# A change to a kernel

A Trainium2 kernel in Tile for eight cores. Each change is traced through the code before it is run; then its result is given, and at the end why.

## The inputs

From the reference program:

~~~python
kernel_name = 'mk_prb_d1_jaxref_r4_431418'
~~~

The reference program's inputs, by name, type and shape, before any split over the cores:

~~~text
L0_attn_hidden_states: bfloat16 [8, 512, 512]
L0_attn_w_q: bfloat16 [512, 512]
L0_attn_w_kv: bfloat16 [64, 512]
L0_attn_w_proj: bfloat16 [512, 512]
L0_attn_b_proj: bfloat16 [512]
L0_ffn_gate_w: bfloat16 [32, 512]
L0_ffn_gate_bias: bfloat16 [32]
L0_ffn_fc1_w: bfloat16 [256, 512]
L0_ffn_fc2_w: bfloat16 [512, 256]
L0_ffn_w1: bfloat16 [32, 256, 256]
L0_ffn_w2: bfloat16 [32, 256, 256]
L0_ffn_shared_up_w: bfloat16 [1024, 512]
L0_ffn_shared_down_w: bfloat16 [512, 1024]
~~~

## The kernel

This version passes the check below.

~~~python
import numpy as np
import ml_dtypes
import concourse.tile as tile
import concourse.bass as bass
from concourse import mybir
from concourse.dve_ops import TENSOR_MUL_SAT, TENSOR_TENSOR_REDUCE_ADD_MIN
from concourse.libnrt import (PhysicalAddress, get_dma_mask_from_physical,
                              logical_to_physical_core_id)
F32 = mybir.dt.float32
BF = mybir.dt.bfloat16
FP16 = mybir.dt.float16
U16 = mybir.dt.uint16
U32 = mybir.dt.uint32
I32 = mybir.dt.int32
AF = mybir.ActivationFunctionType
ALU = mybir.AluOpType
AX = mybir.AxisListType
NBF = ml_dtypes.bfloat16
def input_shard_spec():
    return {"L0_attn_hidden_states": (("core_a", "core_b", "hbm"), None, None)}
def _tables():
    d = 32
    inv = 1.0 / 10000.0 ** (np.arange(0, d, 2, dtype=np.float32) / d)
    t = np.arange(512, dtype=np.float32)
    fr = np.einsum("i,j->ij", t, inv)
    fr = np.concatenate([fr, fr], -1)
    sb = (np.arange(0, d, 2, dtype=np.float32) + 0.4 * d) / (1.4 * d)
    pw = (t - 256) / 128
    sc = sb[None, :] ** pw[:, None]
    sc = np.concatenate([sc, sc], -1)
    sgn = np.concatenate([-np.ones(16), np.ones(16)])[None, :]
    cq, sq = np.cos(fr) * sc, np.sin(fr) * sc * sgn
    ck, sk = np.cos(fr) / sc / 32, np.sin(fr) / sc / 32 * sgn
    tb = np.stack([cq, sq, ck, sk], 1)
    return np.ascontiguousarray(
        tb.reshape(4, 128, 4, 32).transpose(1, 0, 2, 3)).astype(np.float32)
def kernel(tc, ins, outs):
    nc = tc.nc
    x = ins["L0_attn_hidden_states"][0]
    W = {k[3:]: v for k, v in ins.items()}
    of = outs[0].rearrange("b s f -> (b s) f")
    E = mybir.EngineType
    p_ = np.arange(128)
    cb = np.zeros((128, 768), np.float32)
    cb[:, 0:128] = np.eye(128)
    cb[:, 128:256] = p_[:, None] < p_[None, :]
    cb[:, 640:768] = np.triu(np.full((128, 128), -1e30), 1)
    ch = np.zeros((128, 184), np.float16)
    ch[:, 0:16] = np.arange(16)
    ch[:, 16:48] = np.arange(32) - 32
    ch[:, 48:176] = (p_[:, None] % 16 == p_[None, :] % 16)
    ch[:, 176:184] = (p_[:, None] // 16 == np.arange(8)[None, :])
    tb_ = _tables().reshape(128, 512).astype(NBF)
    c16_d = nc.inline_tensor(np.concatenate([cb.astype(NBF).view(np.uint16), tb_.view(np.uint16),
                                             ch.view(np.uint16)], 1), "c16_c")
    cf = np.zeros((128, 4 + 512), np.float32)
    cf[:, 0:4] = p_[:, None] + 128 * np.arange(4)[None, :]
    cf[:, 4:] = _tables().reshape(128, 512)
    cf_d = nc.inline_tensor(cf, "cf_c")
    with tc.sbuf_pool(name="s", bufs=1) as sp, tc.psum_pool(name="pa", bufs=1) as pa:
        def T(shape, dt, name, bufs=1, tag=None):
            return sp.tile(shape, dt, name=name, bufs=bufs, tag=tag or name)
        def PS(name, shape=(128, 512), dt=F32, tag="mm", bufs=None, pool=pa):
            bufs = bufs or {"mm": 2}.get(tag, 1)
            return pool.tile(list(shape), dt, name=name, tag=tag, bufs=bufs)
        man = tc.manual_schedule(engines={E.PE, E.Activation, E.DVE, E.SP, E.Pool})
        man.__enter__()
        def tload(dst, src):
            return nc.sync.dma_start_transpose(out=dst, in_=src)
        def loadT(name, src, cols, **kw):
            t = T([128, cols // 128, src.shape[0]], BF, name, **kw)
            tload(t[:], src)
            return t
        xs = T([128, 4, 512], BF, "xs")
        for b in range(4):
            (nc.sync if b < 2 else nc.scalar).dma_start(out=xs[:, b, :], in_=x[b * 128:(b + 1) * 128, :])
        xT = loadT("xT", x, 512, tag="b4")
        gT = loadT("gT", W["ffn_gate_w"][:, :], 512)
        cct = T([128, 1464], U16, "cct")
        nc.sync.dma_start(out=cct[:], in_=c16_d[:, :])
        cbt = cct[:, 0:768].bitcast(BF)
        tabh = cct[:, 768:1280].bitcast(BF).rearrange("p (b k d) -> p b k d", b=4, k=4)
        cht = cct[:, 1280:1464].bitcast(FP16)
        idn, tri = cbt[:, 0:128], cbt[:, 128:256]
        gbias = T([128, 32], BF, "gbias")
        nc.scalar.dma_start(out=gbias[:],
                            in_=W["ffn_gate_bias"].rearrange("(o e) -> o e", o=1).broadcast_to([128, 32]))
        ones = T([128, 128], BF, "ones")
        nc.vector.memset(ones[:], 1.0)
        warm = T([128, 1], F32, "warm")
        nc.vector.memset(warm[:], 1.0)
        epst = T([128, 2], F32, "epst")
        nc.vector.memset(epst[:, 0:1], 1e-5)
        nc.vector.memset(epst[:, 1:2], 1e-30)
        nc.scalar.preload_act_table_set("natural_log_exp_and_others")
        wkvT = loadT("wkvT", W["attn_w_kv"][:, :], 512)
        cft = T([128, 516], F32, "cft")
        nc.sync.dma_start(out=cft[:], in_=cf_d[:, :])
        tab = cft[:, 4:516].rearrange("p (b k d) -> p b k d", b=4, k=4)
        wqT = loadT("wqT", W["attn_w_q"][:, :], 512)
        fc1T = loadT("fc1T", W["ffn_fc1_w"][:, :], 512)
        upT = loadT("upT", W["ffn_shared_up_w"][:, :], 512)
        w1f = W["ffn_w1"].rearrange("e i l -> (e i) l")
        w2f = W["ffn_w2"].rearrange("e l i -> (e l) i")
        w1T = [[T([128, 2, 1024], BF, f"w1T{g}{i}") for i in range(2)] for g in range(4)]
        w2T = [[T([128, 2, 1024], BF, f"w2T{g}{i}") for i in range(2)] for g in range(4)]
        downT = T([128, 8, 512], BF, "downT", 1, "upT")
        fc2T = T([128, 2, 512], BF, "fc2T", 1, "fc1T")
        bpr = T([128, 512], BF, "bpr")
        def wload():
            for g in range(4):
                for i in range(2):
                    r0 = g * 2048 + i * 1024
                    yield tload(w1T[g][i][:], w1f[r0:r0 + 1024, :])
                    yield tload(w2T[g][i][:], w2f[r0:r0 + 1024, :])
                if g == 1:
                    yield nc.sync.dma_start(out=bpr[:], in_=W["attn_b_proj"].rearrange("(o e) -> o e", o=1)
                                            .broadcast_to([128, 512]))
                    yield tload(downT[:, 0:4, :], W["ffn_shared_down_w"][:, 0:512])
                    yield tload(downT[:, 4:8, :], W["ffn_shared_down_w"][:, 512:1024])
            yield tload(projT[:], W["attn_w_proj"][:, :])
            yield tload(fc2T[:], W["ffn_fc2_w"][:, :])
        wl = wload()
        def wnext(n):
            for _ in range(n):
                next(wl, None)
        wnext(3)
        gsc = T([128, 4, 8], F32, "gsc")
        nc.gpsimd.memset(gsc[:], -1e30)
        g2 = T([128, 4, 8], F32, "g2")
        nc.gpsimd.memset(g2[:], 3e38)
        idx = T([128, 136], U16, "idx")
        nc.gpsimd.memset(idx[:, 128:136], 0)
        idw = T([128, 40], U16, "idw")
        nc.gpsimd.memset(idw[:, 32:40], 0)
        sw = T([128, 2, 4, 128], BF, "sw")
        nc.gpsimd.memset(sw[:], 0.0)
        swT = T([128, 512, 2], BF, "swT")
        cidx = T([128, 4, 40], U16, "cidx")
        nc.gpsimd.memset(cidx[:], 0)
        vaug = T([128, 4, 33], BF, "vaug")
        nc.gpsimd.memset(vaug[:, :, 32:33], 1.0)
        yg = [T([128, 516, 2], BF, f"yg{g}") for g in range(4)]
        for g in range(4):
            nc.gpsimd.memset(yg[g][:], 0.0)
        st = T([128, 4, 6], F32, "st")
        mv = T([128, 4, 2], F32, "mv")
        rs = T([128, 4], F32, "rs")
        xn = T([128, 4, 512], BF, "xn", 1, "xnon")
        xnT = T([128, 4, 512], BF, "xnT")
        for b in range(4):
            nc.vector.bn_stats(out=st[:, b, :], in_=xs[:, b, :])
            nc.vector.bn_aggr(out=mv[:, b, :], in_=st[:, b, :])
        nc.scalar.activation(rs[:], mv[:, :, 1], AF.Ln, bias=epst[:, 0:1])
        nc.scalar.activation(rs[:], rs[:], AF.Exp, scale=-0.5)
        nb = T([128, 4], F32, "nb")
        nc.vector.scalar_tensor_tensor(nb[:], mv[:, :, 0], -1.0, rs[:], op0=ALU.mult, op1=ALU.mult)
        pb1_cm = tc.psum_pool(name="pb1", bufs=1)
        pb1 = pb1_cm.__enter__()
        GA = lambda name, shape, dt=F32: PS(name, shape, dt, tag="ga", bufs=2, pool=pb1)
        pg = GA("pg", (128, 5, 32))
        for c in range(4):
            nc.tensor.matmul(pg[:, 4, :], lhsT=ones[:], rhs=gT[:, c, :], start=(c == 0), stop=False,
                             skip_group_check=True)
        for b in range(4):
            for c in range(4):
                nc.tensor.matmul(pg[:, b, :], lhsT=xT[:, c, b * 128:(b + 1) * 128], rhs=gT[:, c, :],
                                 start=False, stop=(b == 3 and c == 3), skip_group_check=True)
        bce = lambda ap: ap.unsqueeze(2).broadcast_to([128, 4, 32])
        lg = T([128, 4, 32], F32, "lg")
        gs = T([128, 32], F32, "gs")
        tmp = T([128, 4, 32], F32, "tmpg")
        sg = T([128, 4, 32], F32, "sg")
        def normv(b):
            if b < 2:
                nc.scalar.activation(xn[:, b, :], xs[:, b, :], AF.Identity, bias=nb[:, b:b + 1], scale=rs[:, b:b + 1])
            else:
                nc.vector.tensor_scalar(xn[:, b, :], xs[:, b, :], mv[:, b, 0:1], rs[:, b:b + 1],
                                        op0=ALU.subtract, op1=ALU.mult)
        def norm(b):
            if b < 2:
                normv(b)
            pt = PS(f"xt{b}", (128, 4, 128), BF, tag="q", bufs=2, pool=pb1)
            for c in range(4):
                nc.tensor.transpose(pt[:, c, :], xn[:, b, c * 128:(c + 1) * 128], idn)
            return pt
        xt = {}
        for b in (2, 3):
            normv(b)
        for b in range(2):
            xt[b] = norm(b)
        nc.vector.tensor_copy(gs[:], pg[:, 4, :])
        nc.vector.tensor_tensor(tmp[:], gs[:].unsqueeze(1).broadcast_to([128, 4, 32]), bce(mv[:, :, 0]), ALU.mult)
        nc.vector.tensor_tensor(lg[:], pg[:, 0:4, :], tmp[:], ALU.subtract)
        nc.vector.tensor_tensor(lg[:], lg[:], bce(rs[:]), ALU.mult)
        nc.scalar.activation(sg[:], lg[:], AF.Exp, scale=-1.0)
        for b in range(4):
            if b > 1:
                xt[b] = norm(b)
            nc.scalar.copy(xnT[:, :, b * 128:(b + 1) * 128], xt[b][:])
        nc.vector.tensor_scalar(sg[:], sg[:], 1.0, None, op0=ALU.add)
        nc.vector.reciprocal(sg[:], sg[:])
        sb = T([128, 4, 32], F32, "sb")
        nc.vector.tensor_tensor(sb[:], sg[:], gbias[:].unsqueeze(1).broadcast_to([128, 4, 32]), ALU.add)
        hs = T([128, 8, 512], BF, "hs")
        upp = {}
        def up(i, tag, ev=True):
            p = upp[i] = PS(f"up{i}", tag=tag, pool=pa if tag != "pp" else psp)
            for c in range(4):
                nc.tensor.matmul(p[:], lhsT=upT[:, c, i * 128:(i + 1) * 128], rhs=xnT[:, c, :],
                                 start=(c == 0), stop=(c == 3))
            if ev:
                up_out(i)
        def up_out(i):
            p = upp[i]
            if i > 5:
                nc.vector.tensor_scalar(hs[:, i, :], p[:], 0.0, None, op0=ALU.max)
            else:
                nc.scalar.activation(hs[:, i, :], p[:], AF.Relu)
        def sq(i, dve):
            if dve:
                nc.vector.tensor_tensor(hs[:, i, :], hs[:, i, :], hs[:, i, :], ALU.mult)
            else:
                nc.scalar.activation(hs[:, i, :], hs[:, i, :], AF.Square)
        pk = PS("pk", (128, 4, 64), tag="mm")
        for b in range(4):
            for c in range(4):
                nc.tensor.matmul(pk[:, b, :], lhsT=xnT[:, c, b * 128:(b + 1) * 128], rhs=wkvT[:, c, :],
                                 start=(b == 0 and c == 0), stop=(b == 3 and c == 3), skip_group_check=True)
        kf = T([128, 4, 32], F32, "kf")
        nc.scalar.copy(kf[:], pk[:, :, 0:32])
        nc.scalar.copy(vaug[:, :, 0:32], pk[:, :, 32:64])
        pq, qf = {}, {}
        def qproj(b):
            pq[b] = PS(f"pq{b}", tag="q", pool=pb1, bufs=2)
            for c in range(4):
                nc.tensor.matmul(pq[b][:], lhsT=xnT[:, c, b * 128:(b + 1) * 128], rhs=wqT[:, c, :],
                                 start=(c == 0), stop=(c == 3))
            tag = "pb" if b in (0, 3) else "pT"
            qf[b] = T([128, 16, 32], BF if b < 3 else F32, f"qf{b}", 3, tag)
            nc.scalar.copy(qf[b][:].rearrange("p h d -> p (h d)"), pq[b][:])
        qproj(0)
        t8 = T([128, 16, 8], F32, "t8")
        for i in range(16):
            nc.vector.max(t8[:, i, :], sb[:, i // 4, (i % 4) * 8:(i % 4) * 8 + 8])
        t8v = t8[:].rearrange("p (b g) k -> p b g k", b=4)
        nc.vector.tensor_tensor(gsc[:, :, 0:4], t8v[:, :, :, 0], t8v[:, :, :, 1], ALU.add)
        g8 = T([128, 4, 8], F32, "g8")
        for b in range(4):
            nc.vector.max(g8[:, b, :], gsc[:, b, :])
        nc.vector.tensor_copy(g2[:, :, 0:2], g8[:, :, 0:2])
        gm = T([128, 4, 8], F32, "gm")
        for b in range(4):
            nc.vector.match_replace(gm[:, b, :], g2[:, b, :], gsc[:, b, :], -2e30)
        sel = T([128, 4, 4], BF, "sel")
        nc.vector.tensor_scalar(sel[:], gm[:, :, 0:4], -2e30, None, op0=ALU.is_equal)
        pr = GA("pr", (128, 5, 4))
        nc.tensor.matmul(pr[:, 0:4, :], lhsT=tri, rhs=sel[:], start=True, stop=False, skip_group_check=True)
        for b in range(3):
            nc.tensor.matmul(pr[:, b + 1:4, :], lhsT=ones[:],
                             rhs=sel[:, b:b + 1, :].broadcast_to([128, 3 - b, 4]),
                             start=False, stop=False, skip_group_check=True)
        for b in range(4):
            nc.tensor.matmul(pr[:, 4, :], lhsT=ones[:], rhs=sel[:, b, :], start=False, stop=(b == 3),
                             skip_group_check=True)
        qproj(3)
        xlp = T([128, 512, 2], BF, "xlp")
        def xlat(l):
            p = PS(f"xl{l}", tag=f"y{l}")
            for c in range(4):
                nc.tensor.matmul(p[:], lhsT=fc1T[:, c, l * 128:(l + 1) * 128], rhs=xnT[:, c, :],
                                 start=(c == 0), stop=(c == 3))
            nc.scalar.copy(xlp[:, :, l], p[:])
        xlat(0)
        qkT = T([128, 4, 5, 128], BF, "qkT")
        qk = [T([128, 640], BF, f"qk{b}") for b in range(4)]
        k1 = T([128, 2, 4, 32], F32, "k1", 3, "h")
        pl = nc.gpsimd
        pl.tensor_tensor(k1[:, 0], kf[:], tab[:, :, 2, :], ALU.mult)
        pl.tensor_tensor(k1[:, 1, :, 0:16], kf[:, :, 16:32], tab[:, :, 3, 0:16], ALU.mult)
        pl.tensor_tensor(k1[:, 1, :, 16:32], kf[:, :, 0:16], tab[:, :, 3, 16:32], ALU.mult)
        for b in range(4):
            pl.tensor_tensor(qk[b][:, 512:640].rearrange("p (j d) -> p j d", j=4),
                             k1[:, 0, b:b + 1, :].broadcast_to([128, 4, 32]),
                             k1[:, 1, b:b + 1, :].broadcast_to([128, 4, 32]), ALU.add)
        def rotary_ops(b, eng):
            dt, tb = (BF, tabh) if b < 3 else (F32, tab)
            q1 = T([128, 16, 32], dt, f"q1{b}", 3, "t")
            q2 = T([128, 16, 32], dt, f"q2{b}", 3, "h")
            pv = qf[b]
            bc = lambda k, lo, hi: tb[:, b, k, lo:hi].unsqueeze(1).broadcast_to([128, 16, hi - lo])
            yield eng.tensor_tensor(q1[:], pv[:], bc(0, 0, 32), ALU.mult)
            yield eng.tensor_tensor(q2[:, :, 0:16], pv[:, :, 16:32], bc(1, 0, 16), ALU.mult)
            yield eng.tensor_tensor(q2[:, :, 16:32], pv[:, :, 0:16], bc(1, 16, 32), ALU.mult)
            yield eng.tensor_tensor(qk[b][:, 0:512].rearrange("p (h d) -> p h d", d=32), q1[:], q2[:], ALU.add)
        def rotary(b, eng):
            for _ in rotary_ops(b, eng):
                pass
        def flip(b):
            tload(qkT[:, b], qk[b][:])
        rotary(3, nc.gpsimd)
        regs, shp, py, hh = {}, {}, {}, {}
        def load_counts(*engines):
            for en in engines:
                _, regs[en] = nc.values_load_multi_w_load_instructions(
                    cnti[0:1, 0:4], engines=[en], min_val=1, max_val=512,
                    skip_runtime_bounds_check_because="counts of 512 tokens, at least 1")
        def shapes():
            for g in range(4):
                n_pe, n_act, n_dve = regs[E.PE][g], regs[E.Activation][g], regs[E.DVE][g]
                sp1, sp2 = nc.tensor.shape_register(2 * g), nc.tensor.shape_register(2 * g + 1)
                nc.tensor.move_shape([sp1, sp2], [[(1, n_pe)], [(2, n_pe)]])
                sa1, sa2, sa3 = (nc.scalar.shape_register(3 * g + i) for i in range(3))
                nc.scalar.move_shape([sa1, sa2, sa3], [[(1, n_act), (512, 2)], [(1, n_act)], [(2, n_act)]])
                sv = (nc.vector.shape_register(2 * g), nc.vector.shape_register(2 * g + 1))
                nc.vector.move_shape(list(sv), [[(1, n_dve)], [(2, n_dve)]])
                shp[g] = (sp1, sp2, sa1, sa2, sa3, sv)
        msb = T([128, 4, 32], F32, "msb")
        gneg = T([128, 4, 4], F32, "gneg")
        v = T([128, 4, 4], F32, "v")
        m8 = T([128, 4, 8], F32, "m8")
        p16 = T([128, 4, 4], F32, "p16")
        c16 = T([128, 4, 4], F32, "c16")
        mk = T([128, 4, 32], F32, "mk")
        cw = T([128, 4, 32], F32, "cw")
        ws = T([128, 4], F32, "ws")
        b16 = T([128, 16, 32], FP16, "b16", 6, "swb")
        a16 = T([128, 16, 16], FP16, "a16")
        a16r = T([128, 16, 8, 16], FP16, "a16r", 3, "pT")
        nc.vector.tensor_scalar(gneg[:], gm[:, :, 0:4], -2e30, -1e30, op0=ALU.not_equal, op1=ALU.mult)
        nc.vector.tensor_tensor(msb[:].rearrange("p b (g k) -> p b g k", g=4),
                                sb[:].rearrange("p b (g k) -> p b g k", g=4),
                                gneg[:].unsqueeze(3).broadcast_to([128, 4, 4, 8]), ALU.add)
        for b in range(4):
            nc.vector.max(m8[:, b, :], msb[:, b, :])
        nc.vector.scalar_tensor_tensor(v[:], pr[:, 0:4, :], -512.0, sel[:], op0=ALU.add, op1=ALU.mult)
        for b in range(4):
            nc.vector.match_replace(mk[:, b, :], m8[:, b, :], msb[:, b, :], -2e30)
        nc.vector.tensor_scalar(p16[:], v[:], 0.0625, -0.46875, op0=ALU.mult, op1=ALU.add)
        nc.vector.scalar_tensor_tensor(cw[:], mk[:], -2e30, sg[:], op0=ALU.is_equal, op1=ALU.mult)
        nc.vector.tensor_scalar(c16[:], p16[:], 12582912.0, -12582912.0, op0=ALU.add, op1=ALU.add)
        nc.vector.tensor_reduce(ws[:], cw[:], axis=AX.X, op=ALU.add)
        nc.vector.scalar_tensor_tensor(p16[:], c16[:], -16.0, v[:], op0=ALU.mult, op1=ALU.add)
        nc.vector.reciprocal(ws[:], ws[:])
        nc.vector.tensor_tensor(a16[:], cht[:, 0:16].unsqueeze(1).broadcast_to([128, 16, 16]),
                                p16[:].rearrange("p b g -> p (b g)").unsqueeze(2).broadcast_to([128, 16, 16]),
                                ALU.is_equal)
        nc.vector.scalar_tensor_tensor(cw[:], cw[:], 2.5, bce(ws[:]), op0=ALU.mult, op1=ALU.mult)
        nc.scalar.activation(cw[:], cw[:], AF.Ln, bias=epst[:, 1:2])
        for l in range(2):
            nc.scalar.activation(sw[:, l].rearrange("p b (g z) -> p b g z", g=4)[:, :, :, 0:4],
                                 cw[:].rearrange("p b (g a l) -> p b g a l", g=4, l=2)[:, :, :, :, l], AF.Exp, scale=0.5)
        xlat(1)
        nc.vector.tensor_tensor(a16[:].rearrange("p (b g) m -> p b (g m)", b=4),
                                a16[:].rearrange("p (b g) m -> p b (g m)", b=4),
                                cft[:, 0:4].unsqueeze(2).broadcast_to([128, 4, 64]), ALU.mult)
        nc.vector.tensor_tensor(b16[:], cht[:, 16:48].unsqueeze(1).broadcast_to([128, 16, 32]),
                                c16[:].rearrange("p b g -> p (b g)").unsqueeze(2).broadcast_to([128, 16, 32]),
                                ALU.is_equal)
        for i in (0, 8):
            nc.vector.tensor_copy(a16r[:, i:i + 8],
                                  a16[:, i:i + 8, :].unsqueeze(2).broadcast_to([128, 8, 8, 16]))
        cnti = T([128, 4], I32, "cnti")
        nc.vector.tensor_scalar(cnti[:], pr[:, 4, :], 1.0, None, op0=ALU.max)
        xpos = T([128, 4, 4, 8], FP16, "xpos")
        nc.vector.tensor_tensor(xpos[:].rearrange("p g b j -> p b g j"),
                                cht[:, 176:184].unsqueeze(1).unsqueeze(1).broadcast_to([128, 4, 4, 8]),
                                v[:].unsqueeze(3).broadcast_to([128, 4, 4, 8]), ALU.mult)
        pw = [PS(f"pw{l}", (128, 4, 128), BF, tag="mm") for l in range(2)]
        for l in range(2):
            for b in range(4):
                nc.tensor.transpose(pw[l][:, b, :], sw[:, l, b, :], idn)
            (nc.vector.tensor_copy, nc.scalar.copy)[l](swT[:, :, l], pw[l][:].rearrange("p b t -> p (b t)"))
        pi = GA("pi", (128, 128))
        for b in range(4):
            for g in range(4):
                nc.tensor.matmul(pi[:, g * 32:(g + 1) * 32],
                                 lhsT=a16r[:, b * 4 + g].rearrange("p a b -> p (a b)"),
                                 rhs=b16[:, b * 4 + g, :], start=(b == 0 and g == 0), stop=(b == 3 and g == 3),
                                 skip_group_check=True)
        qproj(1)
        qproj(2)
        r0 = rotary_ops(0, nc.vector)
        for g in range(4):
            nc.vector.tensor_copy(idw[32 * g:32 * g + 32, 0:32], pi[32 * g:32 * g + 32, g * 32:(g + 1) * 32])
        nc.vector.tensor_copy(idx[:, 0:128], pi[:])
        for _ in r0:
            pass
        flip(0)
        wnext(1)
        load_counts(E.PE, E.Activation)
        pc = GA("pc", (128, 128))
        nc.tensor.matmul(pc[:], lhsT=cht[:, 48:176], rhs=xpos[:].rearrange("p g b j -> p (g b j)"),
                         start=True, stop=True)
        up(0, "y0")
        up(1, "y1")
        nc.vector.tensor_scalar(cidx[:, :, 0:32], pc[:].rearrange("p (g c) -> p g c", g=4), 512.0, None, op0=ALU.add)
        rotary(1, nc.vector)
        flip(1)
        rotary(2, nc.vector)
        xg = T([128, 4, 516, 2], BF, "xg")
        swg = T([128, 516, 2], BF, "swg")
        nc.gpsimd.indirect_copy(out=swg[:].rearrange("p s l -> p (s l)").bitcast(F32),
                                data=swT[:].rearrange("p s l -> p (s l)").bitcast(F32),
                                idxs=idw[:, 0:33], i_know_this_is_slow=True)
        rw = [swg] + [T([128, 512, 2], BF, f"rw{a}") for a in range(1, 4)]
        for a in range(1, 4):
            nc.sync.dma_start(out=rw[a][0:128:32], in_=swg[a:128:32, 0:512, :])
        flip(2)
        flip(3)
        wnext(1)
        for g in range(4):
            nc.gpsimd.indirect_copy(out=xg[:, g].rearrange("p s l -> p (s l)").bitcast(F32),
                                    data=xlp[:].rearrange("p s l -> p (s l)").bitcast(F32),
                                    idxs=idx[:, g * 32:g * 32 + 33], i_know_this_is_slow=True)
        swb = []
        for g in range(4):
            for a in range(4):
                t = T([128, 512, 2], BF, f"swb{g}{a}", 6, "swb")
                nc.gpsimd.partition_broadcast(t[:].rearrange("p s l -> p (s l)"),
                                              rw[a][32 * g:32 * g + 1, 0:512, :].rearrange("p s l -> p (s l)"))
                swb.append(t)
        nc.gpsimd.tensor_tensor(warm[:], warm[:], warm[:], ALU.add)
        pb1_cm.__exit__(None, None, None)
        projT = T([128, 4, 512], BF, "projT", 1, "xnT")
        ps_cm = tc.psum_pool(name="pb2", bufs=1, reuse_waits="tile")
        psp = ps_cm.__enter__()
        on = T([128, 4, 512], BF, "on", 1, "xnon")
        oT = T([128, 4, 4, 128], BF, "oT", 1, "wqT")
        def scores(*units):
            jobs = []
            for m in units:
                B, j = bs[m // 4], m % 4
                nm = f"s{B.b}_{B.n}_{j}"
                B.ps[j] = PS(nm, tag="y1") if B.late and j == 0 else PS(nm, tag="s", bufs=3, pool=psp)
                jobs.append([(B, j, u) for u in range(B.U)])
            for i in range(4):
                for job in jobs:
                    for B, j, u in job[i:i + 1]:
                        nk = B.nk
                        nc.tensor.matmul(B.ps[j][:, u * nk:(u + 1) * nk],
                                         lhsT=qkT[32 * j:32 * j + 32, B.b, B.n * B.U + u, :],
                                         rhs=qkT[32 * j:32 * j + 32, 0:B.b + 1, 4, :], start=True, stop=True)
        class Batch:
            def __init__(self, b, n):
                self.b, self.n, self.nk = b, n, 128 * (b + 1)
                self.U = {0: 4, 1: 2, 2: 1, 3: 1}[b]
                self.late = b == 2 and n > 0
                self.ps, self.pbs, self.pTs = {}, {}, {}
            def softmax(self, j):
                U, nk = self.U, self.nk
                if self.late:
                    i = (self.n * 4 + j) % 4
                    pb = self.pbs[j] = T([128, 1, nk], BF, f"pb{self.b}{self.n}{j}", 1,
                                         ("w1T10", "w1T11", "w2T00", "w2T01")[i])
                else:
                    if j == 0:
                        self.pb = T([128, U, 4, nk], BF, f"pb{self.b}{self.n}", 3, "pb")
                    pb = self.pb[:, :, j, :]
                ms = []
                for u in range(U):
                    s1 = self.ps[j][:, u * nk:(u + 1) * nk]
                    nmx = T([128, 1], F32, f"nmx{self.b}{self.n}{u}{j}", 8, "nmx")
                    nc.vector.custom_op(TENSOR_TENSOR_REDUCE_ADD_MIN, out=s1, in0=s1,
                                        in1=cbt[:, 768 - nk:768], s0=3e38, s1=-1.0,
                                        accum_out=nmx[:])
                    ms.append((s1, nmx))
                    if u < U - 1:
                        yield
                for u, (s1, nmx) in enumerate(ms):
                    nc.scalar.activation(pb[:, u, :], s1, AF.Exp, bias=nmx[:], scale=-1.0)
            def flip_pe(self, j, eng):
                t = self.pTs[j] = T([128, 3, 128], BF, f"pT{self.b}{self.n}{j}", 1,
                                    ("w2T10", "w2T11", "w1T20", "w1T21")[j])
                p = PS(f"fl{self.b}{self.n}{j}", (128, 3, 128), BF, tag="mm")
                for kb in range(3):
                    nc.tensor.transpose(p[:, kb, :], self.pbs[j][:, 0, kb * 128:(kb + 1) * 128], idn)
                eng(t[:], p[:])
            def flip(self):
                b, n, U = self.b, self.n, self.U
                self.pT = T([128, U * 4, b + 1, 128], BF, f"pT{b}{n}", 3, "pT")
                nc.sync.dma_start_transpose(out=self.pT[:].rearrange("p h k q -> p (h k) q"),
                                            in_=self.pb[:].rearrange("p u j k -> p (u j k)"))
            def av(self, w=0, heads=None):
                b, n, U = self.b, self.n, self.U
                u0, u1 = 2 * w, min(2 * w + 2, U)
                nh = 4 * (u1 - u0)
                heads = range(nh) if heads is None else heads
                if heads[0] == 0:
                    self.po = PS(f"po{b}{n}{w}", (128, nh, 33), tag="pp", pool=psp)
                po = self.po
                for h in heads:
                    for kb in range(b + 1):
                        nc.tensor.matmul(po[:, h, :], lhsT=self.pTs[h][:, kb, :] if self.late
                                         else self.pT[:, u0 * 4 + h, kb, :], rhs=vaug[:, kb, :],
                                         start=(h == 0 and kb == 0), stop=(h == nh - 1 and kb == b),
                                         skip_group_check=True)
            def av_out(self, w=0):
                b, n, U, po = self.b, self.n, self.U, self.po
                u0, u1 = 2 * w, min(2 * w + 2, U)
                nh = 4 * (u1 - u0)
                rc = T([128, 8], F32, f"rc{b}{n}{w}", 2, "rc")
                nc.vector.reciprocal(rc[:, 0:nh], po[:, :, 32])
                h0 = (n * U + u0) * 4
                nc.vector.tensor_tensor(
                    on[:, b, h0 * 32:(h0 + nh) * 32].rearrange("p (h d) -> p h d", d=32), po[:, :, 0:32],
                    rc[:, 0:nh].unsqueeze(2).broadcast_to([128, nh, 32]), ALU.mult)
            def out_t(self, cs):
                b = self.b
                pt = self.pt = PS(f"ot{b}{self.n}", (128, 4, 128), BF, tag="pp", pool=psp)
                for c in cs:
                    nc.tensor.transpose(pt[:, c, :], on[:, b, c * 128:(c + 1) * 128], idn)
            def out_c(self, cs):
                nc.scalar.copy(oT[:, self.b, cs[0]:cs[-1] + 1], self.pt[:, cs[0]:cs[-1] + 1, :])
        def ffn1(x_):
            g, e = divmod(x_, 8)
            sp1, sp2, sa1, sa2, sa3, sv = shp[g]
            o = (e % 4) * 256
            t = T([128, 2, 512], BF, f"t{x_}", 3, "t")
            h = hh[x_] = T([128, 2, 512], BF, f"h{x_}", 3, "h")
            for i in range(2):
                if i:
                    yield
                p = PS(f"u{x_}{i}")
                for l in range(2):
                    nc.tensor.matmul(p[:].shape_from_register(sp1),
                                     lhsT=w1T[g][e // 4][:, l, o + i * 128:o + i * 128 + 128],
                                     rhs=xg[:, g, 0:512, l].shape_from_register(sp2),
                                     start=(l == 0), stop=(l == 1))
                nc.vector.custom_op(TENSOR_MUL_SAT, out=t[:, i, :].shape_from_register(sv[0]),
                                    in0=p[:].shape_from_register(sv[0]),
                                    in1=swb[4 * g + e // 2][:, 0:512, e % 2].shape_from_register(sv[1]),
                                    s0=3e38, s1=0.0)
            nc.scalar.activation(h[:].shape_from_register(sa1), t[:].shape_from_register(sa1), AF.Square)
        def ffn2(x_):
            g, e = divmod(x_, 8)
            sp1, sp2, sa1, sa2, sa3, sv = shp[g]
            o = (e % 4) * 256
            if e == 0:
                py[g] = [PS(f"py{g}{l}", tag=f"y{l}") for l in range(2)]
            for l in range(2):
                for i in range(2):
                    nc.tensor.matmul(py[g][l][:].shape_from_register(sp1),
                                     lhsT=w2T[g][e // 4][:, i, o + l * 128:o + l * 128 + 128],
                                     rhs=hh[x_][:, i, :].shape_from_register(sp1),
                                     start=(e == 0 and i == 0), stop=(e == 7 and i == 1))
        def yout(g):
            sp1, sp2, sa1, sa2, sa3, sv = shp[g]
            nc.scalar.activation(yg[g][:, 0:512, 0].shape_from_register(sa3),
                                 py[g][0][:].shape_from_register(sa2), AF.Copy)
            if g < 3:
                nc.scalar.activation(yg[g][:, 0:512, 1].shape_from_register(sa3),
                                     py[g][1][:].shape_from_register(sa2), AF.Copy)
            else:
                nc.vector.tensor_copy(yg[g][:, 0:512, 1].shape_from_register(sv[1]),
                                      py[g][1][:].shape_from_register(sv[0]))
        acc = [T([128, 2, 512], F32, f"acc{i}", 1, f"w1T0{i}") for i in range(2)]
        dn = {}
        def down(b, half):
            if half == 0:
                dn[b] = PS(f"dn{b}", tag="pp", pool=psp) if b != 2 else PS("out2", tag="y0")
            p = dn[b]
            for c in range(4 * half, 4 * half + 4):
                nc.tensor.matmul(p[:], lhsT=hs[:, c, b * 128:(b + 1) * 128], rhs=downT[:, c, :],
                                 start=(c == 0), stop=(c == 7 and b != 2))
        def down_out(b):
            nc.vector.tensor_tensor(acc[b // 2][:, b % 2, :], dn[b][:], xs[:, b, :], ALU.add)
        def bias(b):
            nc.gpsimd.tensor_tensor(acc[b // 2][:, b % 2, :], acc[b // 2][:, b % 2, :], bpr[:], ALU.add)
        yab = T([128, 2, 516, 2], BF, "yab", 1, "b4")
        ylT = T([128, 512, 2], BF, "ylT", 1, "xlp")
        def gather(g):
            nc.gpsimd.indirect_copy(out=yab[:, g % 2].rearrange("p s l -> p (s l)").bitcast(F32),
                                    data=yg[g][:].rearrange("p s l -> p (s l)").bitcast(F32),
                                    idxs=cidx[:, g, 0:33], i_know_this_is_slow=True)
        def join(g):
            a = yab[:, 0, 0:512, :] if g == 1 else ylT[:]
            (nc.vector if g > 1 else nc.gpsimd).tensor_tensor(ylT[:], a, yab[:, g % 2, 0:512, :], ALU.add)
        outp = {}
        def proj(b, cs=range(4), stop=False):
            if b not in outp:
                outp[b] = PS(f"out{b}", tag="mm")
            for c in cs:
                nc.tensor.matmul(outp[b][:], lhsT=oT[:, b, c, :], rhs=projT[:, c, :], start=(c == 0 and b != 2),
                                 stop=stop)
        tok = T([128, 1], F32, "tok")
        gath = [nc.dram_tensor(f"gath{b}", [8, 128, 512], BF) for b in range(4)]
        order = (0, 1, 3, 2)
        def fc2(b, stop=True):
            for c in range(2):
                nc.tensor.matmul(outp[b][:], lhsT=ylT[:, b * 128:(b + 1) * 128, c], rhs=fc2T[:, c, :],
                                 start=False, stop=(stop and c == 1))
        def finish(b):
            nc.vector.tensor_tensor(xs[:, b, :], outp[b][:], xs[:, b, :] if b == 2 else acc[b // 2][:, b % 2, :],
                                    ALU.add)
            nc.sync.dma_start(out=of[b * 128:(b + 1) * 128, :], in_=xs[:, b, :])
        bs = [Batch(0, 0)] + [Batch(1, n) for n in range(2)] + [Batch(2, n) for n in range(4)] + \
             [Batch(3, n) for n in range(4)]
        ALL = (0, 1, 2, 3)
        def flip_late(m):
            bs[m // 4].flip_pe(m % 4, nc.vector.tensor_copy if m % 2 or m > 25 else nc.scalar.copy)
        def step(m, k, mid=None):
            B, j = (-1, -1) if m is None else divmod(m, 4)
            sm = iter(()) if m is None else bs[B].softmax(j)
            f1 = iter(()) if k is None else ffn1(k)
            next(sm, None)
            if mid is not None:
                mid()
            next(f1, None)
            for _ in sm:
                pass
            for _ in f1:
                pass
            if j == 3 and not bs[B].late:
                bs[B].flip()
        scores(0, 1)
        up(2, "mm", False)
        step(0, None)
        up_out(2)
        up(3, "mm")
        up(4, "y0")
        scores(2, 3)
        step(1, None)
        load_counts(E.DVE)
        shapes()
        up(5, "y1")
        up(6, "pp", False)
        up(7, "y0", False)
        step(2, None)
        step(3, None)
        up_out(6)
        up_out(7)
        scores(28, 4)
        wnext(2)
        pe_, out_ = {}, {}
        for i, k in enumerate((14, 15, 19, 20, 23, 24)):
            pe_[k] = (lambda i=i: down((0, 1, 3)[i // 2], i % 2))
            if i % 2:
                out_[k + 1] = (lambda i=i: down_out((0, 1, 3)[i // 2]))
        def plan_av(k, B, w=0):
            pe_[k] = lambda: bs[B].av(w)
            out_[k + 1] = lambda: bs[B].av_out(w)
        plan_av(4, 0, 0)
        plan_av(6, 0, 1)
        pe_[8] = lambda: bs[0].out_t(ALL)
        out_[9] = lambda: bs[0].out_c(ALL)
        plan_av(10, 7)
        plan_av(17, 1)
        plan_av(21, 8)
        plan_av(26, 9)
        for k in range(32):
            c = k // 4
            m = (28 + 2 * c, 4 + c, 29 + 2 * c, None)[k % 4]
            early = k % 8 == 1 and k > 1
            if early:
                ffn2(k - 2)
                yout(k // 8 - 1)
            step(m, k, out_.get(k))
            if k == 0:
                scores(29)
            if m is None:
                if k < 31:
                    scores(30 + 2 * c, 5 + c, 31 + 2 * c)
                else:
                    scores(12, 13, 14)
                if k in (7, 11):
                    for i in range(k - 7, k - 3):
                        sq(i, i % 2 == 1)
            if k in pe_:
                pe_[k]()
            if k > 1 and not early:
                ffn2(k - 2)
            if k % 2 == 1:
                wnext(1)
            if k == 20:
                gather(0)
                gather(1)
                join(1)
                bias(0)
            if k == 28:
                gather(2)
                bias(1)
                bias(3)
        wnext(30)
        A, C = {}, {}
        def at(d, m, *fs):
            d.setdefault(m, []).extend(fs)
        at(A, 16, lambda: finish(0), lambda: bs[2].out_c(ALL))
        at(C, 16, lambda: bs[10].av(), lambda: proj(1), lambda: fc2(1))
        at(A, 17, lambda: bs[10].av_out())
        at(C, 17, lambda: bs[10].out_t(ALL))
        at(A, 18, lambda: bs[10].out_c(ALL), lambda: finish(1))
        at(C, 18, lambda: proj(3), lambda: fc2(3))
        at(C, 19, lambda: bs[3].av())
        at(A, 20, lambda: bs[3].av_out(), lambda: finish(3))
        at(C, 20, lambda: bs[3].out_t((0,)))
        at(A, 21, lambda: bs[3].out_c((0,)))
        at(C, 21, lambda: out2())
        at(C, 22, lambda: bs[4].av())
        at(A, 23, lambda: bs[4].av_out())
        at(C, 23, lambda: proj(2, (0,)))
        at(C, 24, lambda: bs[4].out_t((1,)))
        at(A, 25, lambda: bs[4].out_c((1,)))
        at(C, 26, lambda: bs[5].av(), lambda: proj(2, (1,)))
        at(A, 27, lambda: bs[5].av_out())
        def out2():
            outp[2] = dn[2]
            nc.tensor.matmul(outp[2][:], lhsT=ones[0:1, :], rhs=bpr[0:1, :], start=False, stop=False)
            fc2(2, False)
        ffn2(30)
        step(12, None)
        step(13, None)
        join(2)
        ffn2(31)
        yout(3)
        gather(3)
        nc.gpsimd.memset(tok[:], 0.0)
        scores(15, 16)
        step(14, None)
        step(15, None)
        proj(0)
        scores(17, 18)
        bs[2].av()
        join(3)
        bs[2].av_out()
        down(2, 0)
        down(2, 1)
        fc2(0)
        bs[2].out_t(ALL)
        for m in range(16, 28):
            step(m, None)
            for f in A.get(m, ()):
                f()
            if m > 17:
                flip_late(m - 2)
            if m % 2 == 1 and m < 26:
                scores(*range(m + 2, min(m + 4, 28)))
            for f in C.get(m, ()):
                f()
        flip_late(26)
        bs[5].out_t((2,))
        bs[5].out_c((2,))
        flip_late(27)
        bs[6].av(0, (0, 1, 2))
        proj(2, (2,))
        bs[6].av(0, (3,))
        bs[6].av_out()
        bs[6].out_t((3,))
        bs[6].out_c((3,))
        proj(2, (3,), True)
        finish(2)
        ps_cm.__exit__(None, None, None)
        man.__exit__(None, None, None)
        with tc.collective(replica_groups=[list(range(8))], shared_outs=[g[:] for g in gath] + [tok[:]], sems=4) as cc:
            for arm in tc.SwitchCoreId([mybir.EngineType.Pool], n=512):
                rank = arm.logical % 8
                root = logical_to_physical_core_id(arm.logical - rank, arm.node_id_4 & 1, trn_type="TRN2")
                if rank:
                    pad = PhysicalAddress.from_phys(root, node_id=arm.node_id_4)
                    mask = get_dma_mask_from_physical(arm.pa.phys, root)
                    for b in order:
                        cc.remote_dma(gath[b][rank], xs[:, b, :], remote_sem=cc.sems[b],
                                      pid=pad.pnc, routing_id=pad.rid, dma_engine_mask=mask)
                else:
                    tot = 0
                    cc.wait_entry_barrier(synchronizes=[g[:] for g in gath])
                    for r in range(1, 8):
                        ph = logical_to_physical_core_id(arm.logical + r, arm.node_id_4 & 1, trn_type="TRN2")
                        tot += bin(get_dma_mask_from_physical(ph, root)).count("1")
                    for b in order:
                        cc.wait_inc(cc.sems[b], tot, acquire=[gath[b][:]])
                        nc.gpsimd.dma_start(out=outs[0][1:8, b * 128:(b + 1) * 128, :], in_=gath[b][1:8])
~~~

## The check

Each version is built for the chip and then run in the instruction-level simulator with its race detector on. The run must end, and the outputs must be finite and agree with the reference within bounds. A version can fail by a data race, a semaphore race, a deadlock, NaN or inf, wrong values, a read of memory that it has not written, or a refusal by the build. The simulator fills memory that was never written with NaN and refuses most reads of bytes that still belong to an earlier tile. Tile gives a tile its slot at its first write; tiles of one tag take their slots in the order in which the code first writes them, while other ready work may be reordered; a deadlock over slots is found when the kernel is built. The race detector takes semaphore waits and drains, with what follows from them, as order. Queue order serves between TensorE's matmuls and transposes, except in the row-tile case below; on another engine it does not order a compute instruction's write after an earlier compute instruction's read, whatever the distance. It also counts as data races, when nothing orders them, two engines on one PSUM bank and 32-partition quadrant, reads included; two matmuls from different row tiles of one tiling mode into one bank and quadrant; and two Pool instructions in which different Q7 cores both read or both write the same 16 partitions, the cores being counted from each operand's start partition. A wait on an engine's compute instruction covers its earlier compute instructions. Most reads of SBUF or PSUM bytes last written under another tensor's name are refused, padding included.

## Change 1, to the kernel above

~~~diff
--- before.py
+++ after.py
@@ -682,27 +682,6 @@
                 bias(1)
                 bias(3)
         wnext(30)
-        A, C = {}, {}
-        def at(d, m, *fs):
-            d.setdefault(m, []).extend(fs)
-        at(A, 16, lambda: finish(0), lambda: bs[2].out_c(ALL))
-        at(C, 16, lambda: bs[10].av(), lambda: proj(1), lambda: fc2(1))
-        at(A, 17, lambda: bs[10].av_out())
-        at(C, 17, lambda: bs[10].out_t(ALL))
-        at(A, 18, lambda: bs[10].out_c(ALL), lambda: finish(1))
-        at(C, 18, lambda: proj(3), lambda: fc2(3))
-        at(C, 19, lambda: bs[3].av())
-        at(A, 20, lambda: bs[3].av_out(), lambda: finish(3))
-        at(C, 20, lambda: bs[3].out_t((0,)))
-        at(A, 21, lambda: bs[3].out_c((0,)))
-        at(C, 21, lambda: out2())
-        at(C, 22, lambda: bs[4].av())
-        at(A, 23, lambda: bs[4].av_out())
-        at(C, 23, lambda: proj(2, (0,)))
-        at(C, 24, lambda: bs[4].out_t((1,)))
-        at(A, 25, lambda: bs[4].out_c((1,)))
-        at(C, 26, lambda: bs[5].av(), lambda: proj(2, (1,)))
-        at(A, 27, lambda: bs[5].av_out())
         def out2():
             outp[2] = dn[2]
             nc.tensor.matmul(outp[2][:], lhsT=ones[0:1, :], rhs=bpr[0:1, :], start=False, stop=False)
@@ -723,21 +702,63 @@
         bs[2].av()
         join(3)
         bs[2].av_out()
-        down(2, 0)
-        down(2, 1)
         fc2(0)
         bs[2].out_t(ALL)
-        for m in range(16, 28):
-            step(m, None)
-            for f in A.get(m, ()):
-                f()
-            if m > 17:
-                flip_late(m - 2)
-            if m % 2 == 1 and m < 26:
-                scores(*range(m + 2, min(m + 4, 28)))
-            for f in C.get(m, ()):
-                f()
+        step(16, None)
+        down(2, 0)
+        step(17, None)
+        bs[2].out_c(ALL)
+        scores(19, 20)
+        flip_late(16)
+        down(2, 1)
+        step(18, None)
+        finish(0)
+        bs[10].av()
+        flip_late(17)
+        proj(1)
+        step(19, None)
+        bs[10].av_out()
+        scores(21, 22)
+        flip_late(18)
+        fc2(1)
+        bs[10].out_t(ALL)
+        step(20, None)
+        finish(1)
+        bs[10].out_c(ALL)
+        flip_late(19)
+        step(21, None)
+        scores(23, 24)
+        flip_late(20)
+        bs[3].av()
+        proj(3)
+        step(22, None)
+        bs[3].av_out()
+        flip_late(21)
+        fc2(3)
+        bs[3].out_t((0,))
+        step(23, None)
+        bs[3].out_c((0,))
+        scores(25, 26)
+        flip_late(22)
+        bs[4].av()
+        step(24, None)
+        bs[4].av_out()
+        finish(3)
+        flip_late(23)
+        out2()
+        step(25, None)
+        scores(27)
+        bs[4].out_t((1,))
+        flip_late(24)
+        step(26, None)
+        bs[4].out_c((1,))
+        flip_late(25)
+        bs[5].av()
+        proj(2, (0,))
+        step(27, None)
+        bs[5].av_out()
         flip_late(26)
+        proj(2, (1,))
         bs[5].out_t((2,))
         bs[5].out_c((2,))
         flip_late(27)
~~~

### Trace

**1. The diff, hunk by hunk.**
- Hunk 1 removes the `A`, `C` and `at` tables, which placed `finish`, `av`, `out_t`, `out_c`, `proj`, `fc2` and `out2` around steps 16 to 27.
- Hunk 2 moves `down(2, 0)` and `down(2, 1)` (PSUM tag `y0`) from before `fc2(0)` to after steps 16 and 17. It replaces the loop over m by a straight line of calls. The moved calls touch PSUM tags `mm` (2 slots), `pp` (1), `s` (3), `y1` (1) and `y0` (1), and SBUF tags `w1T10`, `w1T11`, `w2T00`, `w2T01` (late `pbs`) and `w2T10`, `w2T11`, `w1T20`, `w1T21` (late `pTs`), one slot each. No new shape, operand or semaphore appears.

**2. Is every call still made?** The loop issued `scores` 19,20 / 21,22 / 23,24 / 25,26 / 27 after steps 17, 19, 21, 23 and 25, and the new text does the same at those steps. `flip_late` 16 to 25 each appear once, and 26 and 27 remain at the end. `av` for batches 10, 3, 4 and 5, `proj` 1, 3, 2(0) and 2(1), `fc2` 1 and 3, `out2` and `finish` 0, 1 and 3 are all present. No work is lost.

**3. Is the moved `down(2, ·)` in order?** `out2` does `outp[2] = dn[2]` after both halves, and `proj(2, (0,))` comes later still. The first matmul, with `start=(c == 0)`, is `down(2, 0)` at c = 0, and later ones pass False. Tag `y0` was last held by `py[3][0]`, which `yout(3)` reads earlier. This closes.

**4. Tag `pp`, one slot.** The order is po of batch 2, its `out_t`, po of batch 10, its `out_t`, po of batch 3, its `out_t((0,))`, po of batch 4. Each `out_c` or `av_out` stands in the text before the next user: `bs[2].out_c(ALL)` before `bs[10].av()`, `bs[10].out_c(ALL)` before `bs[3].av()`, `bs[3].out_c((0,))` before `bs[4].av()`. By text order nothing is wrong, provided those ACT and DVE instructions can run.

**5. `oT` reads.** `proj(1)` reads `oT[:, 1]`, written by `bs[2].out_c(ALL)` after step 17. `proj(3)` reads `oT[:, 3]`, written by `bs[10].out_c(ALL)` after step 20. Writers precede readers.

**6. Late `pbs` slots.** The tag depends only on j, since `(self.n * 4 + j) % 4` equals j. Step 20 writes `w1T10` again; its previous tile belongs to unit 16 and was read by `flip_late(16)` two steps before. Steps 21, 22 and 23 reuse the tiles read by `flip_late` 17, 18 and 19, all earlier. This closes.

**7. Late `pTs` slots.** `flip_pe` takes a one-slot tag by j: j = 0 is `w2T10`. Unit 16 is batch 4, j = 0; unit 20 is batch 5, j = 0. So the copy in `flip_late(20)` may write only after `bs[4].av()` has read `bs[4].pTs[0]`. Where does that read stand?
- Before: iteration 22 runs `flip_late(m - 2)`, unit 20, then C[22], which is `bs[4].av()`. PE issues three transposes, then at once the av matmuls. The ACT copy waits for those matmuls, and nothing on PE between needs ACT to get past it.
- After: the sequence is `flip_late(20)`, `bs[3].av()`, `proj(3)`, `step(22)`, `bs[3].av_out()`, `flip_late(21)`, `fc2(3)`, `bs[3].out_t((0,))`, `step(23)`, `bs[3].out_c((0,))`, `scores(25, 26)`, `flip_late(22)`, and only then `bs[4].av()`.

The wait is thus stretched over two more steps, and the question is whether PE can reach `bs[4].av()` while that copy is held.

**8. Tag `mm` while the copy is held.** Unit 20 is even and not above 25, so its copy is `nc.scalar.copy`. It is the only reader of the PSUM tile `fl…` of unit 20, which keeps one `mm` slot until the copy runs. `proj(3)` then does `outp[b] = PS(f"out{b}", tag="mm")`, taking the other slot; its release is `finish(3)`, after step 24. `flip_late(21)` now asks for a third `mm` tile with `p = PS(...)`. Both slots are held: one waits for the copy, which waits for `bs[4].av()`; the other waits for `finish(3)`, whose `fc2(3)` follows on PE. The transposes of unit 21 are PE instructions that stand before both `fc2(3)` and `bs[4].av()`.

So PE at the transposes of unit 21 waits for an `mm` slot, the slot waits for the ACT copy of unit 20, the copy waits for `w2T10`, and `w2T10` waits for PE's `bs[4].av()`, behind those transposes. That is a cycle.

**9. Could the order be relaxed?** The block runs under `tc.manual_schedule(engines={E.PE, E.Activation, E.DVE, E.SP, E.Pool})`, which names all five engines, so each engine's stream is taken as written. The Trainium skill on PSUM says matmuls start and complete in program order, so hardware lifts nothing either. Even if the `mm` tiles had room, a second cycle stands. `step(22)` puts its `AF.Exp` on ACT behind the held copy, and ScalarE's queue is strict FIFO. `flip_late(22)` transposes what that Exp writes, on PE, ahead of `bs[4].av()`.

**10. Is an earlier stop possible?** For units 16 to 19 the tags `w2T10` to `w1T21` were last held by weight tiles of groups 1 and 2, whose FFN reads are long issued. In `mm`, `out0` and unit 16 share the slots. `finish(0)` frees one before unit 17. `out1` then follows the copy of 16, unit 18 follows the copy of 17, and `finish(1)` frees a slot before unit 19. No earlier cycle appears.

**11. Remaining places.** `flip_late(23)`, 24 and 25 come after `bs[4].av()`. `flip_late(24)` and `flip_late(25)` precede `bs[5].av()`, whose tiles `w2T10` and `w2T11` they replace, so the same pattern occurs again: the ACT copy of 24 is held, and `step(26)` and `flip_late(25)` stand between. This is a later instance of the same trouble.

**12. Weighing.** Values, space and operands look unchanged, and no unordered access was found, since the slot waits are what order the reuse. The fault met first is the cycle of step 8. It holds on every schedule that keeps the written order per engine, and slot cycles are found when the kernel is built. The forecast is a deadlock over `mm` and `w2T10`. The residual doubt is whether the scheduler could hoist `bs[4].av()` ahead.

Verdict before the run: it deadlocks (chance of passing: 5 in 100).

### Result

The version deadlocked.

~~~text
concourse.bass_interp.DeadlockException: Deadlock detected!
Tile pT220_1765 (needed by I-1770, InstTensorCopy from kernel.py::478) is waiting for a slot of tag 'w2T10' of pool 's' (bufs=1); all of that tag's slots are held by pT210_1676.
Tile fl221_1797 (needed by I-1798, InstMatmult from kernel.py::477) is waiting for a slot of tag 'mm' of pool 'pa' (bufs=2); all of that tag's slots are held by fl220_1766, out3_1784.
If the tiles on a line above must be live at the same time, raise bufs= for their tag or give some of them another tag.
Core 0, ins I-1792, InstActivation from kernel.py::471 deadlocked waiting for instruction I-1770, InstTensorCopy from kernel.py::478 to start in instruction I-1792
Core 0, ins I-1799, InstMatmult from kernel.py::477 deadlocked waiting for instruction I-1798, InstMatmult from kernel.py::477 to start in instruction I-1799
Core 0, ins I-1800, InstMatmult from kernel.py::477 deadlocked waiting for instruction I-1799, InstMatmult from kernel.py::477 to start in instruction I-1800
Core 0, ins I-1801, InstTensorCopy from kernel.py::478 deadlocked waiting for instruction I-1798, InstMatmult from kernel.py::477 to complete in instruction I-1801
Core 0, ins I-1801, InstTensorCopy from kernel.py::478 deadlocked waiting for instruction I-1800, InstMatmult from kernel.py::477 to complete in instruction I-1801
Core 0, ins I-1802, InstMatmult from kernel.py::591 deadlocked waiting for instruction I-1800, InstMatmult from kernel.py::477 to start in instruction I-1802
Core 0, ins I-1803, InstMatmult from kernel.py::591 deadlocked waiting for instruction I-1802, InstMatmult from kernel.py::591 to start in instruction I-1803
Core 0, ins I-1805, InstMatmult from kernel.py::512 deadlocked waiting for instruction I-1803, InstMatmu
~~~

## Trying a fix

Step 8 found it: `pT220` waits on `w2T10`, held by `pT210`; `fl221` waits on `mm`, held by `fl220` and `out3`. Flips 20 to 22 must follow `bs[4].av()`; likewise flips 24 and 25 must follow `bs[5].av()`, step 11's repeat.

~~~diff
--- before.py
+++ after.py
@@ -729,10 +729,8 @@
         step(21, None)
         scores(23, 24)
-        flip_late(20)
         bs[3].av()
         proj(3)
         step(22, None)
         bs[3].av_out()
-        flip_late(21)
         fc2(3)
         bs[3].out_t((0,))
@@ -740,6 +738,8 @@
         bs[3].out_c((0,))
         scores(25, 26)
+        bs[4].av()
+        flip_late(20)
+        flip_late(21)
         flip_late(22)
-        bs[4].av()
         step(24, None)
         bs[4].av_out()
@@ -750,9 +750,9 @@
         scores(27)
         bs[4].out_t((1,))
-        flip_late(24)
         step(26, None)
         bs[4].out_c((1,))
+        bs[5].av()
+        flip_late(24)
         flip_late(25)
-        bs[5].av()
         proj(2, (0,))
         step(27, None)
~~~

Each refilled `pTs` slot now has its last reader earlier on PE. Flips 20 to 22 share the `mm` slot beside `out3`, and their copies need nothing later. They still precede `step(24)`, which rewrites `w1T10`. `bs[4].out_c((1,))` no longer stands behind a held copy, so `bs[5].av()` gets `pp`. No space is added; an unseen race hidden by the deadlock is the remaining risk. Chance of passing: 90 in 100.

The patched version passed the check.

The run confirms that the patched order builds and passes; it was not run on a chip. It cures the fault, giving up the early place of flips 20, 21 and 24; flips 22 and 25 keep their place among the steps, and `bs[4].av()` and `bs[5].av()` now stand ahead of them. "must follow" is too strong: in the passing kernel `flip_late(20)` and `flip_late(24)` stand directly before their `av`. "step 11's repeat" is inexact: the later cycle runs through `pp`. No run tested the moves of flips 24 and 25 alone.

## Why change 1 failed

The deciding rule, from the code and the message: under `manual_schedule` each engine it names follows the written order, and a tile waits for an earlier holder when all of its tag's slots are held. In the passing kernel `bs[4].av()` stood right after `flip_late(20)`, with no other PE work between, so the held copy kept nothing from its reader.

By the code, a further cycle stood behind those of steps 8 and 9. A PSUM slot is not free until its reader has run, and `bs[4].out_c((1,))`, which frees `pp` for `bs[5].av()`, stood on ACT behind unit 24's copy, which waited for that `av`.

On a chip. The build stops while the instructions are being ordered, so no program exists and nothing reaches a chip.

The trace in hindsight. The forecast of the trace was right, by the right cause: steps 7 and 8 name both tags. Step 11 is false in "so the same pattern occurs again". With unit 24's copy held, the flip of unit 25 still finds an `mm` slot, since `finish(3)` has freed `out3`. The later cycle runs through `pp` instead. That cycle was never run by itself; the patched version lacks it, because flips 24 and 25 follow `bs[5].av()`. The doubt in step 12 about hoisting `bs[4].av()` is settled: it was not hoisted.

To carry over. When a reordering under a manual schedule moves the last reader of a tile past later steps, find the next tile that needs its slot, and that tile's first writer. Check whether what that writer holds meanwhile, such as a PSUM slot or its engine's queue, is needed before that reader.
